# A change to a kernel

A Trainium2 kernel in raw Bass. Each change is traced through the code before it is run; then its result is given, and at the end why.

## The inputs

From the reference program:

~~~python
kernel_name = 'mk_recurrent_d4_jaxref_r8_a13bc9'
~~~

The reference program's inputs, by name, type and shape:

~~~text
L0_attn_x: float32 [4, 1024, 128]
L0_attn_fwd_in_proj_w: float32 [548, 128]
L0_attn_fwd_conv_w: float32 [288, 1, 4]
L0_attn_fwd_conv_b: float32 [288]
L0_attn_fwd_dt_bias: float32 [4]
L0_attn_fwd_A_log: float32 [4]
L0_attn_fwd_Dp: float32 [4]
L0_attn_fwd_norm_w: float32 [256]
L0_attn_fwd_out_proj_w: float32 [128, 256]
L0_attn_bwd_in_proj_w: float32 [548, 128]
L0_attn_bwd_conv_w: float32 [288, 1, 4]
L0_attn_bwd_conv_b: float32 [288]
L0_attn_bwd_dt_bias: float32 [4]
L0_attn_bwd_A_log: float32 [4]
L0_attn_bwd_Dp: float32 [4]
L0_attn_bwd_norm_w: float32 [256]
L0_attn_bwd_out_proj_w: float32 [128, 256]
L0_attn_layer_out_proj_w: float32 [128, 256]
L0_attn_layer_scale: float32 [128]
L0_ffn_w_fc: float32 [512, 128]
L0_ffn_b_fc: float32 [512]
L0_ffn_w_proj: float32 [128, 512]
L0_ffn_b_proj: float32 [128]
L1_attn_w_in: float32 [128, 384]
L1_attn_b_in: float32 [384]
L1_attn_w_out: float32 [128, 128]
L1_attn_b_out: float32 [128]
L1_ffn_W1: float32 [512, 128]
L1_ffn_b1: float32 [512]
L1_ffn_W2: float32 [128, 512]
L1_ffn_b2: float32 [128]
L1_ffn_scale: float32 []
L2_attn_Wqkv: float32 [128, 384]
L2_attn_bqkv: float32 [384]
L2_attn_Wproj: float32 [128, 128]
L2_attn_bproj: float32 [128]
L2_ffn_router_w: float32 [32, 128]
L2_ffn_router_bias: float32 [32]
L2_ffn_gate_w: float32 [32, 128, 128]
L2_ffn_up_w: float32 [32, 128, 128]
L2_ffn_down_w: float32 [32, 128, 128]
L2_ffn_sgate_w: float32 [512, 128]
L2_ffn_sup_w: float32 [512, 128]
L2_ffn_sdown_w: float32 [128, 512]
L3_attn_Wq: float32 [128, 128]
L3_attn_bq: float32 [128]
L3_attn_Wk: float32 [128, 128]
L3_attn_bk: float32 [128]
L3_attn_Wv: float32 [128, 128]
L3_attn_bv: float32 [128]
L3_attn_Wo: float32 [128, 128]
L3_attn_bo: float32 [128]
L3_ffn_W1: float32 [8, 128, 512]
L3_ffn_b1: float32 [8, 512]
L3_ffn_W2: float32 [8, 512, 128]
L3_ffn_b2: float32 [8, 128]
L3_ffn_Wr: float32 [128, 8]
L3_ffn_br: float32 [8]
~~~

## The kernel

This version passes the check below. Parts that the changes do not touch are left out, as marked.

~~~python
from contextlib import ExitStack, contextmanager
import math
import numpy as np
import concourse.bass as bass
from concourse import mybir
F32 = mybir.dt.float32
BF16 = mybir.dt.bfloat16
U32 = mybir.dt.uint32
ALU = mybir.AluOpType
ACT = mybir.ActivationFunctionType
X = mybir.AxisListType.X
P = 128
D = 128
BATCH, T = 4, 1024
NT = T // P
HALF = 512
# ... lines 17 to 19 left out
MH, MP, MS = 4, 64, 16
INNER = MH * MP
SLOT = 32
XB = INNER + MS
CONV = INNER + 2 * MS
HID = 512
QB = 32
QBITS = 3
EXP_MASK = 0x7F800000
ROUND = 1.5 * 2.0 ** (23 - QBITS)
NH, DH = 16, 8
GH = 4
NG = NH // GH
# ... lines 33 to 38 stand in the diff
CH = HID // P
def bcast(ap, n):
    return ap.unsqueeze(len(ap.shape)).to_broadcast([*ap.shape, n])
def build(nc, a, out):
    with ExitStack() as ctx:
        build_program(nc, a, out, ctx)
def build_program(nc, a, out, ctx):
    sems = []
    sem_scope = [ctx]
    def sem(name):
        s = sem_scope[0].enter_context(nc.semaphore(name))
        sems.append(s)
# ... lines 51 to 62 left out
    def sb(c, name, shape, dt=F32):
        return c.enter_context(nc.sbuf_tensor(name, shape, dt))
    def ps(c, name, shape, dt=F32):
        return c.enter_context(nc.psum_tensor(name, shape, dt))
    def linker(eng, s):
        n = [0]
        def link(ins):
            n[0] += 1
            ins.then_inc(s, 1)
# ... lines 72 to 83 left out
    def cols(half):
        return xT[:, half * HALF:(half + 1) * HALF]
    def tile_cols(ap, t):
        return ap[:, t * P:(t + 1) * P]
    W = {}
    load_list = []
    def weight(name, shape, dt=F32):
        W[name] = sb(ctx, "w_" + name, shape, dt)
        load_list.append((W[name], a[name]))
        return W[name]
    for name, shape in (
        ("wz", [P, 2, INNER]), ("wdt", [P, 2, SLOT]),
        ("dt_bias", [2 * SLOT, 1]), ("cb_xb", [1, 2 * XB]), ("cb_b", [MS, 2]), ("cb_c", [P, 2]),
        ("sel_head", [2 * SLOT, 2 * MH * P]), ("sel_group", [2 * SLOT, 2 * P]), ("block_mask", [P, INNER]),
# ... lines 98 to 105 left out
        ("head_mask", [P, D]), ("head_ones", [P, NH]),
# ... lines 107 to 110 left out
    weight("mask_q", [P, P], BF16)
    ident8 = sb(ctx, "ident8", [P, NT, P])
    wtap = sb(ctx, "wtap", [P, 2, TAPS, CONV])
    wtap_c = sb(ctx, "wtap_c", [P, 2, TAPS, MH * SLOT])
    wcomb = sb(ctx, "wcomb", [P, 2, 2, D])
    skip = sb(ctx, "skip", [P, 2, MH, P])
    neg_a = sb(ctx, "neg_a", [2 * SLOT, 1])
    wfc_q = sb(ctx, "wfc_q", [P, HID], BF16)
# ... lines 119 to 126 stand in the diff
        link(dve.tensor_reduce(amax, v, X, ALU.max, apply_absolute_value=True))
        link(dve.tensor_scalar(amax, amax, 2.0 ** -126, None, ALU.max))
        link(dve.tensor_scalar(fill.bitcast(U32), amax.bitcast(U32), EXP_MASK, None, ALU.bitwise_and))
        link(dve.tensor_scalar(fill, fill, ROUND, None, ALU.mult))
        link(dve.tensor_tensor(tmp.rearrange("p (g k) -> p g k", k=QB), v, bcast(fill, QB), ALU.add))
        return dve.tensor_tensor(dst.rearrange("p (g k) -> p g k", k=QB),
                                 tmp.rearrange("p (g k) -> p g k", k=QB), bcast(fill, QB), ALU.subtract)
    def prepare():
        with ExitStack() as c:
# ... lines 136 to 142 left out
            alog = sb(c, "alog", [2 * SLOT, 1])
            ea = sb(c, "ea", [2 * SLOT, 1])
# ... lines 145 to 155 left out
            psw = ps(c, "psw", [P, 2, 2, D])
            pst = ps(c, "pst", [P, 2, HID], BF16)
            psc = ps(c, "psc", [1, E3 * D])
            psb = ps(c, "psb", [P, D])
            loaded, dve_step, filled, ready, exped = (sem("p_" + n) for n in ("loaded", "dve_step", "filled", "ready", "exped"))
            evac, stored = sem("p_evac"), sem("p_stored")
# ... lines 162 to 164 left out
            with nc.Block() as block:
                @block.sync
                def _(sp):
# ... lines 168 to 173 left out
                    sp.dma_start(negc_dram.rearrange("(o e) d -> o e d", o=1), l3_negc[:]).then_inc(stored, 16)
                    sp.wait_ge(stored, 16)
# ... lines 176 to 189 left out
                def _(dve):
# ... lines 191 to 196 left out
                    for e in range(2):
                        dve.tensor_tensor(wtap[:, e], cw[:, e], wx[:, e].unsqueeze(1).to_broadcast([P, TAPS, CONV]), ALU.mult)
                        last = dve.tensor_tensor(skip[:, e], ident[:].unsqueeze(1).to_broadcast([P, MH, P]),
                                                 bcast(dp[:, e * MH:(e + 1) * MH], P), ALU.mult)
                    link(last)
                    for e in range(2):
                        for h in range(MH):
                            last = dve.tensor_copy(wtap_c[:, e, :, h * SLOT:h * SLOT + MS], wtap[:, e, :, XB:CONV])
# ... lines 205 to 220 left out
                def _(pe):
# ... lines 222 to 231 left out
                    for e in range(E3):
                        for m in range(CH):
                            pe.matmul(psc[:, e * D:(e + 1) * D], rb1[:, e, m:m + 1], w2[:, e, m], start=m == 0, stop=m == CH - 1)
                            last = pe.matmul(psb[:], rb1[:, e, m:m + 1].to_broadcast([P, P]), w2[:, e, m],
                                             start=False, stop=e == E3 - 1 and m == CH - 1)
                    last.then_inc(evac, 1)
    def layer_norm(name, reverse=None, load=None):
        with ExitStack() as c:
# ... lines 240 to 242 left out
            psx = ps(c, name + "psx", [P, T])
            step, sumsq, std, normed, turned, loaded, kept = (
                sem(name + n) for n in ("step", "sumsq", "std", "normed", "turned", "loaded", "kept"))
            total, nmean, ss, sd, rstd = (st[:, i] for i in range(5))
            with nc.Block() as block:
# ... lines 248 to 268 left out
                def _(act):
# ... lines 270 to 272 left out
                    act.copy(xT, psx[:]).then_inc(kept, 1)
# ... lines 274 to 359 left out
    def scan_direction(d, src, dt_tok, da_z, da_first, s_dir):
        n = f"m{d}_"
        with ExitStack() as c:
# ... lines 363 to 391 left out
            with nc.Block() as block:
                @block.tensor
                def _(pe):
                    for i, (kind, k, _) in enumerate(jobs):
                        if i >= len(ring):
                            pe.wait_ge(*freed[i - len(ring)])
                        slot = ring[i % len(ring)]
# ... lines 399 to 424 left out
                    def scores(t):
# ... lines 426 to 430 left out
                        slot = ring[t % len(ring)]
# ... lines 432 to 470 left out
                def _(act):
                    for i, (kind, k, who) in enumerate(jobs):
# ... lines 473 to 475 left out
                        slot = ring[i % len(ring)]
                        flat = slot[:].rearrange("p a b -> p (a b)")
                        if kind == "first":
                            ins = act.copy(e_sb[:], flat)
                        elif kind == "b":
                            ins = act.activation(bT[:], flat[0:MS], ACT.Silu, bias=W["cb_b"][:, d:d + 1])
                        elif kind == "c":
                            ins = act.activation(cT[:], flat, ACT.Silu, bias=W["cb_c"][:, d:d + 1])
                        elif kind == "z":
                            ins = act.activation(zs[:, k], flat, ACT.Silu)
                        else:
                            ins = act.activation(xb[:, 2 * k:2 * k + 2], slot[:, :, 0:XB], ACT.Silu)
                        ins.then_inc(evac, 1)
# ... lines 489 to 491 left out
                def _(dve):
# ... lines 493 to 507 left out
                    for t in range(NT):
                        slot = ring[t % len(ring)]
# ... lines 510 to 514 left out
                        if t == 0:
                            dve.tensor_tensor(state[:, 0], slot[:, 0, P:P + INNER], W["block_mask"][:], ALU.mult).then_inc(st_s, 1)
# ... lines 517 to 531 left out
                def _(pool):
# ... lines 533 to 545 left out
                    for t in range(NT):
                        last = pool.tensor_tensor(bw[:, t, :, 0:MS], xb[:, t, INNER:XB].unsqueeze(1).to_broadcast([P, MH, MS]),
# ... lines 548 to 554 left out
    def quantised_ffn():
        with ExitStack() as c:
# ... lines 557 to 568 left out
            psq = ps(c, "f0_psq", [P, T], BF16)
            psh = ps(c, "f0_psh", [P, 2, HID])
            pst = ps(c, "f0_pst", [P, 2, 2 * HID], BF16)
            pso = ps(c, "f0_pso", [P, NT, D])
# ... lines 573 to 575 left out
            with nc.Block() as block:
# ... lines 577 to 636 left out
                def _(act):
                    act.wait_ge(turned, 1)
                    act.copy(xqT[:], psq[:]).then_inc(xq_s, 1)
                    for t in range(NT + 2):
# ... lines 641 to 645 left out
                        if t >= 2:
                            act.wait_ge(hturned, t - 1)
                            if t >= 4:
                                act.wait_ge(out_s, t - 3)
                            act.copy(hqT[:, t % 2], pst[:, t % 2, 0:HID]).then_inc(hqT_s, 1)
                    act.wait_ge(out_s, NT)
                    act.activation(gate[:], pso[:], ACT.Silu).then_inc(gate_s, 1)
    def attention(layer):
        alibi = layer == 1
        n = f"a{layer}_"
# ... lines 656 to 666 stand in the diff
                parts = [sb(c, n + f"parts{i}", [P, PARTS, T], BF16) for i in range(2)]
                ring = [ps(c, f"{n}qring{i}", [P, 2, HALF]) for i in range(4)]
                made, v_out, formed, step, cut, rest, stored = (
                    sem(n + s) for s in ("made", "v_out", "formed", "step", "cut", "rest", "stored"))
                jobs = [0, 1, "v"] if alibi else [0, 3, 1, 4, "v"]
                with nc.Block() as block:
                    @block.tensor
                    def _(pe):
                        for i, job in enumerate(jobs):
                            slot = ring[i % 4]
                            if i >= 4:
                                pe.wait_ge(formed, 1)
                            if job == "v":
                                for t in range(NT):
                                    to = slot[:, t // 4, (t % 4) * P:(t % 4 + 1) * P]
                                    pe.matmul(to, tile_cols(xT, t), wqkv[:, 2 * D:3 * D], start=True, stop=False)
                                    last = pe.matmul(to, ones_row[:], bv[:], start=False, stop=True)
                            else:
                                for k in range(2):
                                    last = pe.matmul(slot[:, k], wqkv[:, job * D:(job + 1) * D], cols(k), start=True, stop=True)
                            last.then_inc(made, 1)
                    @block.vector
                    def _(dve):
                        link = linker(dve, step)
                        for i in range(2):
                            if alibi:
# ... lines 693 to 706 left out
                    def _(act):
                        for i in range(2):
                            act.wait_ge(formed, i + 1)
                            act.copy(parts[i][:, 0], f[i][:]).then_inc(cut, 1)
                            act.wait_ge(rest, 2 * i + 1)
                            act.copy(parts[i][:, 1], g[i][:]).then_inc(cut, 1)
                        act.wait_ge(made, len(jobs))
                        v = ring[(len(jobs) - 1) % 4]
                        act.copy(v_aug[:, :, :, 0:DH], v[:].rearrange("p a (t h e) -> p (a t) h e", t=NT // 2, h=NH)).then_inc(v_out, 1)
                    @block.gpsimd
# ... lines 717 to 722 stand in the diff
                            pool.wait_ge(cut, 2 * i + 2)
                            pool.tensor_tensor(parts[i][:, 2], g[i][:], parts[i][:, 1], ALU.subtract).then_inc(rest, 1)
                    @block.sync
# ... lines 726 to 738 stand in the diff
                mparts = sb(c, n + "mparts", [P, PARTS, GH * NT], BF16)
# ... lines 740 to 748 stand in the diff
                ring_made, ring_freed, m_ready, st_made, exped, pv_done, o_made, o_evac, step = (
                    sem(n + s) for s in ("ring_made", "ring_freed", "m_ready", "st_made", "exped", "pv_done",
                                         "o_made", "o_evac", "astep"))
                def max_events(g):
                    ev = [("max", g, h, qi, piece) for qi in range(NT) for piece in range(1 + qi // 4) for h in range(GH)]
                    return ev + [("turn_max", g)]
                order = max_events(0)
                for g in range(NG):
# ... lines 757 to 773 stand in the diff
                    order.remove(("turn_out", g, 1))
                    at = order.index(("scores", g + 1, 0, 2, 0))
                    order.insert(at, ("turn_out", g, 1))
                ring_kinds = ("max", "turn_max", "turn_out")
                ring_order = [e for e in order if e[0] in ring_kinds]
                ring_at = {e: i for i, e in enumerate(ring_order)}
                score_at = {e: i for i, e in enumerate(e for e in order if e[0] == "scores")}
                value_at = {e: i for i, e in enumerate(e for e in order if e[0] == "values")}
                def span(ch, j):
                    return max(0, j * P - ch * HALF)
                with nc.Block() as block:
                    @block.sync
                    def _(sp):
                        def load(g):
# ... lines 788 to 804 stand in the diff
                            sp.wait_ge(m_stored[g], 16)
                            sp.dma_start(qa[g % NQ][max_rows:rows].rearrange("s h t -> s (h t)"),
                                         m_parts_dram[g % 2].rearrange("(s r) t -> s (r t)", s=PARTS)).then_inc(m_loaded[g], 16)
                        for g in range(min(NQ, NG)):
                            load(g)
                        for g in range(NG):
                            load_max(g)
                            if NQ <= g + 2 < NG:
# ... lines 813 to 834 stand in the diff
                            elif kind == "turn_max":
                                pe.wait_ge(m_ready, g + 1)
                                pe.transpose(slot[:].bitcast(BF16)[0:PARTS * GH * NT, 0:P],
                                             mparts[:].rearrange("p s r -> p (s r)"), identb[:]).then_inc(ring_made, 1)
                            elif kind == "scores":
                                _, _, ch, j, pair = e
                                s = score_at[e]
                                if (ch, j, pair) == (0, 0, 0):
# ... lines 843 to 845 left out
                                lo = span(ch, j)
                                diag = j >= 4 * ch
                                for k in range(2):
                                    h = 2 * pair + k
                                    to = sring[s % 2][:, k]
                                    ins = pe.matmul(to[:, lo:HALF], ka[g % NQ][:, h, j * P:(j + 1) * P],
                                                    qa[g % NQ][:, h, ch * HALF + lo:(ch + 1) * HALF], start=True, stop=not diag)
                                    if diag:
                                        ins = pe.matmul(to[:, lo:lo + P], identb[:], W["mask_t"][:], start=False, stop=True)
                                ins.then_inc(st_made, 1)
                            elif kind == "values":
                                _, _, ch, j = e
# ... lines 858 to 868 stand in the diff
                            else:
                                _, _, ch = e
                                chunk = 2 * g + ch
                                pe.wait_ge(o_evac, chunk + 1)
                                for k in range(4):
                                    ins = pe.transpose(slot[:, k * P:(k + 1) * P], osb[:, chunk % 2, k * P:(k + 1) * P], ident[:])
                                ins.then_inc(ring_made, 1)
                    @block.scalar
                    def _(act):
                        for e in order:
                            if e[0] == "scores":
                                _, g, ch, j, pair = e
                                s = score_at[e]
                                v = value_at[("values", g, ch, j)]
                                act.wait_ge(st_made, s + 1)
                                if pair == 0 and v >= NP_:
                                    act.wait_ge(pv_done, v - NP_ + 1)
                                lo = span(ch, j)
                                act.activation(prob[:, v % NP_, 2 * pair:2 * pair + 2, lo:HALF], sring[s % 2][:, :, lo:HALF],
                                               ACT.Exp).then_inc(exped, 1)
                            elif e[0] == "values" and e[3] == 4 * e[2] + 3:
                                chunk = 2 * e[1] + e[2]
# ... lines 891 to 903 stand in the diff
                                _, _, h, qi, piece = e
                                width = min((qi + 1) * P, (piece + 1) * HALF) - piece * HALF
                                dve.tensor_reduce(mpart[:, g % 2, h, qi, piece:piece + 1], slot[:, 0:width], X, ALU.max).then_inc(ring_freed, 1)
                                if (h, qi, piece) == (GH - 1, NT - 1, 1):
                                    dve.wait_ge(ring_freed, r + 1)
                                    neg, rest = mneg[:, 0], mneg[:, 1]
                                    link(dve.tensor_reduce(neg, mpart[:, g % 2].rearrange("p h q s -> p (h q) s"), X, ALU.max))
# ... lines 911 to 915 left out
                            elif e[0] == "turn_max":
                                dve.tensor_copy(mT[:, g % 2], slot[:].bitcast(BF16)[0:PARTS * GH * NT, 0:P]).then_inc(ring_freed, 1)
                            else:
                                ch = e[2]
                                o = slot[:].rearrange("p (b h s) -> p b h s", b=4, h=GH)
                                link(dve.reciprocal(rden[:, ch], o[:, :, :, DH]))
                                dve.tensor_tensor(att[:, 4 * ch:4 * ch + 4, g * GH * DH:(g + 1) * GH * DH].rearrange("p b (h e) -> p b h e", h=GH),
                                                  o[:, :, :, 0:DH], bcast(rden[:, ch], DH), ALU.mult).then_inc(ring_freed, 1)
            project_out(n, att, W[f"l{layer}_wo"], W[f"l{layer}_bo"])
    def project_out(n, att, wo, bo):
        with ExitStack() as c:
            attT = sb(c, n + "attT", [P, T])
            ps1 = ps(c, n + "po_turn", [P, T])
            ps2 = ps(c, n + "po_out", [P, NT, D])
            turned, kept, done, stored = (sem(n + "po_" + s) for s in ("turned", "kept", "done", "stored"))
            with nc.Block() as block:
                @block.tensor
                def _(pe):
                    for t in range(NT):
                        ins = pe.transpose(ps1[:, t * P:(t + 1) * P], att[:, t], ident[:])
                    ins.then_inc(turned, 1)
                    pe.wait_ge(kept, 1)
                    for t in range(NT):
                        pe.matmul(ps2[:, t], attT[:, t * P:(t + 1) * P], wo[:], start=True, stop=False)
                        ins = pe.matmul(ps2[:, t], ones_row[:], bo[:], start=False, stop=True)
                    ins.then_inc(done, 1)
                @block.scalar
                def _(act):
                    act.wait_ge(turned, 1)
                    act.copy(attT[:], ps1[:]).then_inc(kept, 1)
                    act.wait_ge(done, 1)
                    act.copy(s_att[:], ps2[:]).then_inc(stored, 1)
    def lora_ffn():
        with ExitStack() as c:
            rows = sb(c, "f1_rows", [1, 16, D])
# ... lines 951 to 956 left out
            psw = ps(c, "f1_psw", [P, 2, HID])
            psh = [ps(c, f"f1_psh{i}", [P, T]) for i in range(2)]
            pso = ps(c, "f1_pso", [P, NT, D])
            loaded, scaled, outer, w_s, up, gelu_s, out_s, gate_s, step = (
                sem("f1_" + n) for n in ("loaded", "scaled", "outer", "w_s", "up", "gelu_s", "out_s", "gate_s", "step"))
            with nc.Block() as block:
                @block.sync
                def _(sp):
                    sp.dma_start(rows[:], xn[1:17, 0:1]).then_inc(loaded, 16)
                @block.vector
                def _(dve):
                    link = linker(dve, step)
                    dve.wait_ge(loaded, 16)
                    dve.tensor_scalar(even[:], rows[:, 0:16:2], W["l1_scale"][:], None, ALU.mult).then_inc(scaled, 1)
# ... lines 971 to 977 left out
                def _(pe):
                    pe.wait_ge(scaled, 1)
                    for e in range(4):
                        pe.matmul(psw[:, 0, e * P:(e + 1) * P], rows[:, 2 * e + 1], even[:, e], start=True, stop=True)
                    for r in range(CH):
                        for e in range(4):
                            ins = pe.matmul(psw[:, 1, r * P + e * 32:r * P + (e + 1) * 32], rows[:, 9 + 2 * e], even[:, 4 + e, r:D:CH],
                                            start=True, stop=True)
                    ins.then_inc(outer, 1)
                    pe.wait_ge(w_s, 2)
                    for m in range(CH):
                        if m >= 2:
                            pe.wait_ge(gelu_s, m - 1)
                        for k in range(2):
                            ins = pe.matmul(psh[m % 2][:, k * HALF:(k + 1) * HALF], w1[:, m * P:(m + 1) * P], cols(k), start=True, stop=True)
                        ins.then_inc(up, 1)
                    pe.wait_ge(gelu_s, CH)
                    for t in range(NT):
                        pe.matmul(pso[:, t], ones_row[:], W["l1_b2"][:], start=True, stop=False)
                        for m in range(CH):
                            ins = pe.matmul(pso[:, t], hT[:, m, t * P:(t + 1) * P], w2[:, m], start=False, stop=m == CH - 1)
                    ins.then_inc(out_s, 1)
# ... lines 1000 to 1013 left out
    def first_max(dve, link, probs, rank, n_e, eq, top, hot):
        rank_b = rank[:].unsqueeze(1).to_broadcast([P, NT, n_e])
# ... lines 1016 to 1020 left out
    def route(n, router, rbias, rank, n_e, finish):
        with ExitStack() as c:
# ... lines 1023 to 1030 left out
            with nc.Block() as block:
                @block.tensor
                def _(pe):
                    for t in range(NT):
                        pe.matmul(psl[:, t], tile_cols(xT, t), router[:], start=True, stop=False)
                        ins = pe.matmul(psl[:, t], ones_row[:], rbias[:], start=False, stop=True)
                    ins.then_inc(made, 1)
# ... lines 1038 to 1047 left out
    def topk_experts():
        n = "e2_"
        NE = E2 + SHARED
        with ExitStack() as c0:
# ... lines 1052 to 1068 left out
            with ExitStack() as c:
# ... lines 1070 to 1072 left out
                part = sb(c, n + "part", [P, 2, 4, D])
                acc = sb(c, n + "acc", [P, NT, D])
# ... lines 1075 to 1086 left out
                with nc.Block() as block:
# ... lines 1088 to 1097 left out
                    def _(pe):
                        def down(s, k):
                            wait(pe, h_ready, s + 1)
                            wait(pe, dn_freed, s - 1)
                            for t in range(4):
                                ins = pe.matmul(psd[k % 2][:, t], h[:, k % 2, t * P:(t + 1) * P], w[(k // 2) % 2][:, 2], start=True, stop=True)
                            ins.then_inc(dn_made, 1)
                        def steps(it):
# ... lines 1106 to 1120 left out
                    def _(act):
                        def steps(it):
# ... lines 1123 to 1131 left out
                        act.activation(acc[:], acc[:], ACT.Silu).then_inc(gate_s, 1)
                    @block.vector
                    def _(dve):
                        def weigh(s, e, k):
# ... lines 1136 to 1139 left out
                            dve.tensor_tensor(part[:, k % 2], psd[k % 2][:], bcast(wt, D), ALU.mult).then_inc(dn_freed, 1)
                        def steps(it):
# ... lines 1142 to 1155 left out
                    def _(pool):
                        def steps(it):
# ... lines 1158 to 1164 left out
                        pool.memset(acc[:], 0.0).then_inc(zeroed, 1)
# ... lines 1166 to 1169 left out
    def linear_attention():
        n = "a3_"
        with ExitStack() as c0:
            att = sb(c0, n + "att", [P, NT, D])
            with ExitStack() as c:
# ... lines 1175 to 1187 left out
                with nc.Block() as block:
# ... lines 1189 to 1192 left out
                    def _(pe):
# ... lines 1194 to 1201 left out
                        for t in range(NT):
                            ins = pe.matmul(pskv[:], qk[:, t, D:2 * D], v[:, t], start=t == 0, stop=t == NT - 1)
                        ins.then_inc(kv_s, 1)
                        for t in range(NT):
                            ins = pe.transpose(psq[:, t * P:(t + 1) * P], qk[:, t, 0:D], ident[:])
                        ins.then_inc(turned, 1)
                        pe.wait_ge(kvb_s, 1)
                        pe.wait_ge(kept, 1)
                        for p2 in range(NT // 2):
                            if p2 >= 2:
                                pe.wait_ge(y_out, p2 - 1)
                            for k in range(2):
                                t = 2 * p2 + k
                                ins = pe.matmul(psy[p2 % 2][:, k, 0:D + NH], qT[:, t * P:(t + 1) * P], kv[:], start=True, stop=True)
                            ins.then_inc(y_s, 1)
                    @block.vector
                    def _(dve):
# ... lines 1219 to 1228 left out
                        for p2 in range(NT // 2):
                            dve.wait_ge(y_s, p2 + 1)
# ... lines 1231 to 1238 left out
                    def _(act):
                        for t in range(NT):
                            act.wait_ge(freed, t + 1)
                            act.copy(v[:, t, 0:D], ring[t % 2][:, 2 * D:3 * D]).then_inc(v_out, 1)
# ... lines 1243 to 1245 left out
                        act.copy(qT[:], psq[:]).then_inc(kept, 1)
            project_out(n, att, W["l3_wo"], W["l3_bo"])
    def top1_experts(x_out):
        n = "e3_"
        with ExitStack() as c0:
# ... lines 1251 to 1255 left out
            with ExitStack() as c:
# ... lines 1257 to 1260 left out
                part = sb(c, n + "part", [P, 2, 4, D])
                acc = sb(c, n + "acc", [P, NT, D])
# ... lines 1263 to 1266 left out
                up_made, relu_s, dn_made, dn_freed, summed, zeroed, gate_s, step, stored, updated = (
                    sem(n + s) for s in ("up_made", "relu_s", "dn_made", "dn_freed", "summed", "zeroed", "gate_s", "step", "stored", "updated"))
# ... lines 1269 to 1274 left out
                with nc.Block() as block:
                    @block.sync
                    def _(sp):
# ... lines 1278 to 1288 left out
                        sp.dma_start(x_out, x[:]).then_inc(stored, 16)
                        sp.wait_ge(stored, 16)
                    @block.tensor
                    def _(pe):
                        def down(s, k):
                            wait(pe, relu_s, (s + 1) * CH)
                            wait(pe, dn_freed, s - 1)
                            for t in range(4):
                                pe.matmul(psd[k % 2][:, t], ones_row[:], negc[(k // 2) % 2][:],
                                          start=True, stop=False)
                                for m in range(CH):
                                    ins = pe.matmul(psd[k % 2][:, t], h[:, k % 2, m, t * P:(t + 1) * P], w2[(k // 2) % 2][:, m],
                                                    start=False, stop=m == CH - 1)
                            ins.then_inc(dn_made, 1)
                        def steps(it):
# ... lines 1304 to 1313 left out
                        steps(0)
                        with pe.Fori(1, ITERS) as it:
                            steps(it)
                        down(LAST - 1, PER - 1)
                    @block.scalar
                    def _(act):
                        def steps(it):
# ... lines 1321 to 1328 left out
                        steps(0)
                        with act.Fori(1, ITERS) as it:
                            steps(it)
                        act.wait_ge(summed, LAST)
                        act.activation(acc[:], acc[:], ACT.Silu).then_inc(gate_s, 1)
                    @block.vector
                    def _(dve):
                        def weigh(s, e, k):
# ... lines 1337 to 1340 left out
                            dve.tensor_tensor(part[:, k % 2], psd[k % 2][:], bcast(wt, D), ALU.mult).then_inc(dn_freed, 1)
                        def steps(it):
                            for k in range(PER):
                                weigh(it * PER + k, it * 2 + k // 2, k)
                        steps(0)
                        with dve.Fori(1, ITERS) as it:
                            steps(it)
                        dve.wait_ge(gate_s, 1)
                        gate_steps(dve, linker(dve, step), acc, prod).then_inc(updated, 1)
                    @block.gpsimd
                    def _(pool):
                        def steps(it):
                            for k in range(PER):
# ... lines 1354 to 1357 left out
                                pool.tensor_tensor(acc[:, 4 * half:4 * half + 4], acc[:, 4 * half:4 * half + 4], part[:, k % 2], ALU.add
                                                   ).then_inc(summed, 1)
                        pool.tensor_copy(acc[:], l3_base[:].unsqueeze(1).to_broadcast([P, NT, D])).then_inc(zeroed, 1)
                        pool.wait_ge(zeroed, 1)
                        steps(0)
                        with pool.Fori(1, ITERS) as it:
                            steps(it)
# ... lines 1365 to 1382 left out
def constants():
    f4, bf = np.float32, mybir.dt.np(BF16)
    c = {"ident": np.eye(P, dtype=f4)}
    sel_head = np.zeros((2 * SLOT, 2, MH, P), f4)
    sel_group = np.zeros((2 * SLOT, 2, MH, SLOT), f4)
    block = np.zeros((MH, SLOT, MH, MP), f4)
    for h in range(MH):
        block[h, :, h] = 1
        for d in range(2):
            sel_head[d * SLOT + h, d, h] = 1
            sel_group[d * SLOT + h, d, h] = 1
    c["sel_head"], c["sel_group"] = sel_head.reshape(2 * SLOT, -1), sel_group.reshape(2 * SLOT, -1)
    c["block_mask"] = block.reshape(P, INNER)
    at = np.arange(P)
    c["mask_q"] = np.where(at[None, :] > at[:, None], NEG, 0.0).astype(bf)
    c["mask_t"] = np.where(at[:, None] > at[None, :], NEG, 0.0).astype(bf)
    start = 2 ** (-2 ** (-(math.log2(NH) - 3)))
    bias = (np.array([start * start ** i for i in range(NH)], f4)[:, None] * np.arange(T, dtype=f4)).astype(f4)
    parts = []
    for _ in range(PARTS):
# ... lines 1403 to 1409 stand in the diff
    c["rope_cos"] = np.tile(np.repeat(np.cos(angle), 2, axis=1).T, (NH, 1)).astype(f4)
    c["rope_sin"] = np.tile((np.repeat(np.sin(angle), 2, axis=1) * np.tile(sign, DH // 2)).T, (NH, 1)).astype(f4)
    c["head_mask"] = (at[:, None] // DH == at[None, :] // DH).astype(f4)
    c["head_ones"] = (at[:, None] // DH == np.arange(NH)[None, :]).astype(f4)
    for n in (E2, E3):
        c[f"rank{n}"] = np.tile(np.arange(n, 0, -1, dtype=f4), (P, 1))
    return c
def layouts(i):
    f4 = np.float32
    both = ("fwd", "bwd")
    def m(name):
        return [np.asarray(i[f"L0_attn_{d}_{name}"]) for d in both]
    def pad(v, n):
        w = np.zeros((n, *v.shape[1:]), f4)
# ... lines 1424 to 1429 left out
    a["wdt"] = np.stack([pad(w[:, INNER + CONV:].T, SLOT).T for w in proj], 1)
# ... lines 1431 to 1434 left out
    a["cb_c"] = np.stack([np.tile(pad(v[XB:], SLOT), MH) for v in conv_b], 1)
    a["dt_bias"] = np.concatenate([pad(v, SLOT) for v in m("dt_bias")])[:, None]
    a["alog"] = np.concatenate([pad(v, SLOT) for v in m("A_log")])[:, None]
# ... lines 1438 to 1477 left out
def kernel(**inputs):
# ... lines 1479 to 1484 left out
    aps = {k: nc.dram_tensor("in_" + k, v.shape, mybir.dt.from_np(v.dtype), kind="ExternalInput").ap() for k, v in host.items()}
    out = nc.dram_tensor("out", (BATCH, T, D), F32, kind="ExternalOutput").ap()
# ... lines 1487 to 1489 left out
~~~

## The check

Each version is built for the chip and then run in the instruction-level simulator with its race detector on. The run must end, and the outputs must be finite and agree with the reference within bounds. A version can fail by a data race, a semaphore race, a deadlock, NaN or inf, wrong values, a read of memory that it has not written, or a refusal by the build. The simulator fills memory that was never written with NaN and refuses most reads of bytes that still belong to an earlier tile. The race detector takes semaphore waits and drains, with what follows from them, as order. Queue order serves between TensorE's matmuls and transposes, except in the row-tile case below; on another engine it does not order a compute instruction's write after an earlier compute instruction's read, whatever the distance. It also counts as data races, when nothing orders them, two engines on one PSUM bank and 32-partition quadrant, reads included; two matmuls from different row tiles of one tiling mode into one bank and quadrant; and two Pool instructions in which different Q7 cores both read or both write the same 16 partitions, the cores being counted from each operand's start partition. A wait on an engine's compute instruction covers its earlier compute instructions. Most reads of SBUF or PSUM bytes last written under another tensor's name are refused, padding included.

## Change 1, to the kernel above

~~~diff
--- before.py
+++ after.py
@@ -33,6 +33,7 @@
 PARTS = 3
 PAIRS = PARTS * PARTS
 QK_ROWS = PAIRS * DH
+QK_PAD = 96
 NEG = -1.0e30
 E2, TOPK, SHARED = 32, 4, 4
 E3 = 8
@@ -119,8 +120,8 @@
     wpr_q = sb(ctx, "wpr_q", [P, CH, D], BF16)
     l3_base = sb(ctx, "l3_base", [P, D])
     negc_dram = nc.dram_tensor("negc_dram", [E3, D], F32, kind="Internal").ap()
-    q_parts_dram = nc.dram_tensor("q_parts_dram", [PARTS, P, T], BF16, kind="Internal").ap()
-    k_parts_dram = nc.dram_tensor("k_parts_dram", [PARTS, P, T], BF16, kind="Internal").ap()
+    q_parts_dram = nc.dram_tensor("q_parts_dram", [PARTS, DH, NH, T], BF16, kind="Internal").ap()
+    k_parts_dram = nc.dram_tensor("k_parts_dram", [PARTS, DH, NH, T], BF16, kind="Internal").ap()
     m_parts_dram = nc.dram_tensor("m_parts_dram", [2, PARTS * GH * NT, P], BF16, kind="Internal").ap()
     def quantise(dve, link, src, amax, fill, tmp, dst):
         v = src.rearrange("p (g k) -> p g k", k=QB)
@@ -656,11 +657,14 @@
         rope = not alibi
         max_rows = QK_ROWS + (PARTS if alibi else 0)
         rows = max_rows + PARTS
+        NQ = 3
         scale = 1.0 / math.sqrt(DH)
         wqkv, bv = W[f"l{layer}_wqkv"], W[f"l{layer}_bv"]
         with ExitStack() as c0:
             att = sb(c0, n + "att", [P, NT, D])
             v_aug = sb(c0, n + "v_aug", [P, NT, NH, SLOT])
+            qa = [sb(c0, f"{n}qa{i}", [QK_PAD, GH, T], BF16) for i in range(NQ)]
+            ka = [sb(c0, f"{n}ka{i}", [QK_PAD, GH, T], BF16) for i in range(NQ)]
             with ExitStack() as c:
                 f = [sb(c, n + f"f{i}", [P, T]) for i in range(2)]
                 g = [sb(c, n + f"g{i}", [P, T]) for i in range(2)]
@@ -717,6 +721,8 @@
                     def _(pool):
                         pool.memset(v_aug[:, :, :, DH + 1:], 0.0)
                         pool.memset(v_aug[:, :, :, DH:DH + 1], 1.0)
+                        for buf in qa + ka:
+                            pool.memset(buf[2 * SLOT:QK_PAD].rearrange("r h t -> r (h t)").bitcast(F32), 0.0)
                         for i in range(2):
                             pool.wait_ge(cut, 2 * i + 1)
                             pool.tensor_tensor(g[i][:], f[i][:], parts[i][:, 0], ALU.subtract).then_inc(rest, 1)
@@ -726,13 +732,12 @@
                     def _(sp):
                         for i, dram in enumerate((q_parts_dram, k_parts_dram)):
                             sp.wait_ge(rest, 2 * i + 2)
-                            sp.dma_start(dram.rearrange("s p t -> p s t"), parts[i][:]).then_inc(stored, 16)
-                        sp.wait_ge(stored, 32)
+                            for s in range(PARTS):
+                                sp.dma_start(dram[s].rearrange("e h t -> h e t"), parts[i][:, s]).then_inc(stored, 16)
+                        sp.wait_ge(stored, 2 * PARTS * 16)
             with ExitStack() as c:
-                NQ = 3
-                qa = [sb(c, f"{n}qa{i}", [rows, GH, T], BF16) for i in range(NQ)]
-                ka = [sb(c, f"{n}ka{i}", [rows, GH, T], BF16) for i in range(NQ)]
                 NP_ = 3
+                NR = 3
                 prob = sb(c, n + "prob", [P, NP_, GH, HALF])
                 mpart = sb(c, n + "mpart", [P, 2, GH, NT, 2])
                 mneg = sb(c, n + "mneg", [P, 2, GH * NT])
@@ -740,9 +745,9 @@
                 mT = sb(c, n + "mT", [PARTS * GH * NT, 2, P], BF16)
                 osb = sb(c, n + "osb", [P, 2, HALF])
                 rden = sb(c, n + "rden", [P, 2, NT // 2, GH])
-                qring = [ps(c, f"{n}mx{i}", [P, HALF]) for i in range(2)]
+                qring = [ps(c, f"{n}mx{i}", [P, HALF]) for i in range(NR)]
                 sring = [ps(c, f"{n}st{i}", [P, 2, HALF]) for i in range(2)]
-                acc = [ps(c, f"{n}acc{i}", [P, HALF]) for i in range(2)]
+                acc = ps(c, f"{n}acc", [P, HALF])
                 qk_loaded = [sem(f"{n}qk_loaded{i}") for i in range(NG)]
                 m_stored = [sem(f"{n}m_stored{i}") for i in range(NG)]
                 m_loaded = [sem(f"{n}m_loaded{i}") for i in range(NG)]
@@ -757,17 +762,17 @@
                     ahead = max_events(g + 1) if g + 1 < NG else []
                     key_steps = [(ch, j) for ch in range(2) for j in range(4 * ch + 4)]
                     total, done = len(ahead), 0
+                    steps = 2 * len(key_steps)
                     for s, (ch, j) in enumerate(key_steps):
-                        order += [("scores", g, ch, j, pair) for pair in range(2)]
-                        goal = min(total, -(-total * (s + 1) // (len(key_steps) - 2)))
-                        order += ahead[done:goal]
-                        done = goal
+                        for pair in range(2):
+                            order.append(("scores", g, ch, j, pair))
+                            goal = min(total, -(-total * (2 * s + pair + 1) // (steps - 4)))
+                            order += ahead[done:goal]
+                            done = goal
                         if s:
                             order.append(("values", g, *key_steps[s - 1]))
-                        if s and key_steps[s - 1] == (0, 3):
-                            late = ("turn_out", g, 0)
                         if s == 6:
-                            order.append(late)
+                            order.append(("turn_out", g, 0))
                     order += [("values", g, *key_steps[-1])]
                     order.append(("turn_out", g, 1))
                 for g in range(NG - 1):
@@ -788,17 +793,17 @@
                             if g >= NQ:
                                 sp.wait_ge(exped, 24 * (g - NQ + 1))
                             i = g % NQ
-                            hs = slice(g * GH * DH, (g + 1) * GH * DH)
+                            hs = slice(g * GH, (g + 1) * GH)
                             for p1 in range(PARTS):
-                                for p2 in range(PARTS):
-                                    r = (p1 * PARTS + p2) * DH
-                                    for buf, dram, part in ((qa, q_parts_dram, p1), (ka, k_parts_dram, p2)):
-                                        sp.dma_start(buf[i][r:r + DH], dram[part, hs].rearrange("(h e) t -> e h t", e=DH)
-                                                     ).then_inc(qk_loaded[g], 16)
+                                r = slice(p1 * PARTS * DH, (p1 + 1) * PARTS * DH)
+                                for buf, parts in ((qa, q_parts_dram[p1:p1 + 1, :, hs].to_broadcast([PARTS, DH, GH, T])),
+                                                   (ka, k_parts_dram[:, :, hs])):
+                                    sp.dma_start(buf[i][r], parts).then_inc(qk_loaded[g], 16)
                             if alibi:
                                 sp.dma_start(qa[i][QK_ROWS:max_rows], a["ones_rows"]).then_inc(qk_loaded[g], 16)
                                 sp.dma_start(ka[i][QK_ROWS:max_rows], a["alibi"][:, g * GH:(g + 1) * GH]).then_inc(qk_loaded[g], 16)
                             sp.dma_start(ka[i][max_rows:rows], a["ones_rows"]).then_inc(qk_loaded[g], 16)
+                            sp.dma_start(qa[i][max_rows:rows], a["zero_rows"]).then_inc(qk_loaded[g], 16)
                         def load_max(g):
                             sp.wait_ge(ring_freed, ring_at[("turn_max", g)] + 1)
                             sp.dma_start(m_parts_dram[g % 2], mT[:, g % 2]).then_inc(m_stored[g], 16)
@@ -813,22 +818,22 @@
                                 load(g + 2)
                     @block.tensor
                     def _(pe):
-                        n_qk = 2 * PAIRS + (3 if alibi else 1)
+                        n_qk = 2 * PARTS + (4 if alibi else 2)
                         for e in order:
                             kind, g = e[0], e[1]
                             if kind in ring_kinds:
                                 r = ring_at[e]
-                                slot = qring[r % 2]
-                                if r >= 2:
-                                    pe.wait_ge(ring_freed, r - 1)
+                                slot = qring[r % NR]
+                                if r >= NR:
+                                    pe.wait_ge(ring_freed, r - NR + 1)
                             if kind == "max":
                                 _, _, h, qi, piece = e
                                 if (h, qi, piece) == (0, 0, 0):
                                     pe.wait_ge(qk_loaded[g], 16 * n_qk)
                                 lo, hi = piece * HALF, min((qi + 1) * P, (piece + 1) * HALF)
                                 last_piece = piece == qi // 4
-                                ins = pe.matmul(slot[:, 0:hi - lo], qa[g % NQ][0:max_rows, h, qi * P:(qi + 1) * P],
-                                                ka[g % NQ][0:max_rows, h, lo:hi], start=True, stop=not last_piece)
+                                ins = pe.matmul(slot[:, 0:hi - lo], qa[g % NQ][:, h, qi * P:(qi + 1) * P],
+                                                ka[g % NQ][:, h, lo:hi], start=True, stop=not last_piece)
                                 if last_piece:
                                     ins = pe.matmul(slot[:, qi * P - lo:hi - lo], identb[:], W["mask_q"][:], start=False, stop=True)
                                 ins.then_inc(ring_made, 1)
@@ -858,11 +863,11 @@
                                 v = value_at[e]
                                 chunk = 2 * g + ch
                                 pe.wait_ge(exped, 2 * (v + 1))
-                                if j == 0 and chunk >= 2:
-                                    pe.wait_ge(o_evac, chunk - 1)
+                                if j == 0 and chunk:
+                                    pe.wait_ge(o_evac, chunk)
                                 lo = span(ch, j)
                                 for h in range(GH):
-                                    ins = pe.matmul(acc[chunk % 2][h * SLOT:(h + 1) * SLOT, lo:HALF], v_aug[:, j, g * GH + h],
+                                    ins = pe.matmul(acc[h * SLOT:(h + 1) * SLOT, lo:HALF], v_aug[:, j, g * GH + h],
                                                     prob[:, v % NP_, h, lo:HALF], start=j == 0, stop=j == 4 * ch + 3,
                                                     skip_group_check=True)
                                 ins.then_inc(pv_done, 1)
@@ -891,13 +896,13 @@
                                 act.wait_ge(pv_done, value_at[e] + 1)
                                 if chunk >= 2:
                                     act.wait_ge(ring_made, ring_at[("turn_out", (chunk - 2) // 2, chunk % 2)] + 1)
-                                act.copy(osb[:, chunk % 2], acc[chunk % 2][:]).then_inc(o_evac, 1)
+                                act.copy(osb[:, chunk % 2], acc[:]).then_inc(o_evac, 1)
                     @block.vector
                     def _(dve):
                         link = linker(dve, step)
                         link(dve.memset(mpart[:], -3.0e38))
                         for r, e in enumerate(ring_order):
-                            slot = qring[r % 2]
+                            slot = qring[r % NR]
                             g = e[1]
                             dve.wait_ge(ring_made, r + 1)
                             if e[0] == "max":
@@ -1403,7 +1408,7 @@
         parts.append(bias.astype(bf))
         bias = bias - parts[-1].astype(f4)
     c["alibi"] = np.stack(parts)
-    c["ones_rows"] = np.ones((PARTS, GH, T), bf)
+    c["ones_rows"], c["zero_rows"] = np.ones((PARTS, GH, T), bf), np.zeros((PARTS, GH, T), bf)
     freq = (1.0 / f4(10000.0) ** (np.arange(0, DH, 2, dtype=f4) / f4(DH))).astype(f4)
     angle = (np.arange(T, dtype=f4)[:, None] * freq).astype(f4)
     sign = np.array([-1, 1], f4)
~~~

### Trace

1. The hunks, in order.
- `QK_PAD = 96` is new.
- `q_parts_dram`, `k_parts_dram` become `[3, 8, 16, 1024]` bf16.
- `qa`, `ka` (3 each) move to scope `c0`, shape `[96, 4, 1024]` bf16; `NQ = 3` moves up.
- First block, Pool: six new memsets on partitions 64 to 95, no semaphore.
- First block, SP: three stores per tensor, `stored` waited at 96.
- `NR = 3`; `qring` has three banks; `acc` is one bank.
- `order`: max events spread per pair; `late` replaced by a literal.
- `load`: 6 part DMAs instead of 18, a broadcast source, a new `zero_rows` DMA into `qa`.
- PE: `n_qk`, ring wait, max matmul over all 96 partitions.
- `values`: wait `o_evac >= chunk`, single `acc`; ACT copy from `acc`; DVE slot `r % NR`.
- Constant `zero_rows`.

2. Space. PSUM, second block: `qring` 3 banks, `sring` 2 × 2, `acc` 1, total 8 of 8. SBUF: six buffers of 4 × 1024 × 2 = 8 KiB, 48 KiB per partition, as before, but now alive in the first block and in `project_out`. The first block adds `f`, `g` 16 KiB and `parts` 12 KiB, against `prob` 24 KiB plus `osb` 4 KiB and smaller tiles in the second. So the first block's total stays under the second's, which has not grown; `project_out` adds only 4 KiB of `attT`.

3. New memsets. `buf[64:96]` flattened is 4096 bf16, 2048 fp32 words per partition. The start is partition 64, and it is SBUF, which GpSimd can write. Does Pool race with itself? The detector counts two Pool instructions whose different cores write the same 16 partitions, cores counted from each operand's start partition. The `v_aug` memsets start at partition 0, so partitions 64 to 79 fall to core 4 and 80 to 95 to core 5. The new memsets start at 64, so by that count the same partitions fall to cores 0 and 1. The sequence is `pool.memset(v_aug[:, :, :, DH:DH + 1], 1.0)` and directly `pool.memset(buf[2 * SLOT:QK_PAD]...)`, with no wait and no increment between them. Both write partitions 64 to 95, through different cores. The rule as stated speaks of partitions, not bytes, so the different tensors do not clear it. The Trainium skill, GPSIMD Engine Reference, states that a core begins the next Pool instruction once its own share is done. The pair fits the rule.

4. Neighbours on the other side. After the memsets comes `pool.wait_ge(cut, 1)`, a wait on ACT's copy, which follows `formed`, not any Pool instruction. Then `pool.tensor_tensor(g[0][:], ...)` writes all 128 partitions from start 0: partitions 64 to 95 through cores 4 and 5, against cores 0 and 1 of the last memsets. Nothing orders these either, a second pair of the same kind. Among the six memsets the start partition is equal, so the cores agree and that group is clean.

5. Stores. `dram[s].rearrange("e h t -> h e t")` is `[16, 8, 1024]`, the source `parts[i][:, s]` is `[128, 1024]`; partition p = 8h + e lands at `[s, e, h]`, 131072 elements each side. The wait `rest >= 2i + 2` covers Pool's write of part 2 and, through `cut`, ACT's parts 0 and 1. Six DMAs give 96 = `2 * PARTS * 16`, the single wait on `stored`. Whether the builder pairs a 3-dim side with a 2-dim side is not printed, and the Trainium skill does not say; it stays an open refusal risk.

6. Loads. For p1 = 0, 1, 2 rows are 0:24, 24:48, 48:72. `qa` row 24·p1 + 8·p2 + e gets q part p1 (broadcast over p2), `ka` gets k part p2: the old pairing. The skill's DMA page allows a source that repeats. Count: 6 part DMAs, plus 2 with alibi, plus ones and zeros: 10 or 8, equal to `2 * PARTS + (4 if alibi else 2)`. Whether `zero_rows` reaches `a` depends on lines 1479 to 1484, left out.

7. Who writes all 96 rows before the first max matmul? With alibi `max_rows` = 75, `rows` = 78; with rope 72 and 75. Rows below `rows` come from `load(g)`, met by `qk_loaded[g] >= 16 * n_qk`. Rows `rows` to 95 come from the memsets. Their order before the second block runs through Pool's later `.then_inc(rest, 1)`, which covers earlier Pool instructions, then `sp.wait_ge(rest, 2 * i + 2)`; SP issues the loads afterwards and PE waits on those loads. That chain also orders the loads' overwrite of rows 64 to `rows`.

8. Max rows of `qa`. The max matmul reads zeros times ones, adding 0. `load_max(g)` overwrites them after `ring_freed >= ring_at[turn_max] + 1`, which follows DVE's reduces of every max matmul of g and lies after `qk_loaded[g]`. For g = 3, buffer 0: SP's order is `load_max(0)`, `load_max(1)`, `load(3)`; `exped >= 24` means all 24 score events of group 0 are done, so zeros replace the old maxima after their last reader.

9. `order`. Max events: qi 0 to 3 give 16, qi 4 to 7 give 32, plus `turn_max`: 49. `steps` = 24, divisor 20. s = 0: goals 3 and 5. s = 4: 23 and 25. s = 9, pair 1: 49. All are placed by s = 9. `("turn_out", g, 0)` at s = 6 is what `late` held from s = 4.

10. Ring. r = 3 waits `ring_freed >= 1`, DVE's read of r = 0, slot 0; r = 48 waits 46, event 45, slot 0. Each ring event increments `ring_freed` once, so the slot is free before PE rewrites it.

11. Single `acc`. Chunk 1, `values(0,1,0)` at s = 5, waits `o_evac >= 1`; ACT copies after `pv_done` of `values(0,0,3)`, earlier in `order`. Chunk 2 waits `o_evac >= 2`; that copy has no `ring_made` wait. The copy of chunk 2 waits `turn_out(0,0)`, issued at s = 6 of group 0; chunk 3's waits `turn_out(0,1)`, moved before `scores(1,0,2,0)`. Chunk 7 waits 7 likewise. Every wait points backwards in `order`, so no cycle forms, and ACT's bank read ends before PE's `start=True`.

12. Weighing. Counts, ring, `acc`, coverage and values trace clean. First met, on every schedule, is the pair of step 3 in the first attention layer's first block: the `v_aug` memsets and the memsets from partition 64 write the same partitions through different cores, unordered, with step 4's pair behind it. Below that rank the DMA shape pairing of step 5, and the chance that the detector demands more overlap than partitions. The forecast is a data race on Pool.

Verdict before the run: it fails with a data race (chance of passing: 17 in 100).

### Result

The version failed with a data race.

~~~text
RaceCondition: Serialization hazard (Pool instruction with Q7 core 4 writing SBUF partitions 64-79 then Pool instruction with Q7 core 0 writing SBUF partitions 64-79): the earlier instruction is Pool instruction #76 and engine Pool is only synchronized with Pool instructions through #74 when the current instruction issues; two Q7 cores both reading, or both writing, the same 16 SBUF partitions at the same time can corrupt data and hang the Pool engine (seen on trn2 hardware). Make the Pool engine wait for the earlier instruction's completion before it issues the current one.
Earlier instruction:
I-1793 :  PL Memset out=[dt.float32@a1_v_aug_set+8:[[4096, 128], [32, 128]]] mode=Const constant=1065353216 
Current instruction:
I-1794 :  PL Memset out=[dt.float32@a1_qa0_set+131072:[[2048, 32], [1, 2048]]] mode=Const constant=0 
~~~

## Trying a fix

Step 3 found it: #76 is the `v_aug` memset of 1.0, core 4 on partitions 64-79, and the current instruction is the `a1_qa0` memset starting at partition 64, core 0. Sync reaches only #74. The repair must also clear step 4's pair; starting the padding memsets at partition 0 does both.

~~~diff
--- before.py
+++ after.py
@@ -723,5 +723,5 @@
                         pool.memset(v_aug[:, :, :, DH:DH + 1], 1.0)
                         for buf in qa + ka:
-                            pool.memset(buf[2 * SLOT:QK_PAD].rearrange("r h t -> r (h t)").bitcast(F32), 0.0)
+                            pool.memset(buf[:].rearrange("r h t -> r (h t)").bitcast(F32), 0.0)
                         for i in range(2):
                             pool.wait_ge(cut, 2 * i + 1)
~~~

With every operand of this Pool block starting at partition 0, partitions 64 to 95 always belong to cores 4 and 5, against both neighbours. Rows 0 to 63 are now zeroed too, but SP loads them only after `rest`, whose increments follow the memsets, so the later writes are ordered. Space and counts stay the same. The remaining risk is a fault later in the kernel, in the single `acc`, the three-slot ring or the loads, which the first one hid; those traced clean. Chance of passing: 86 in 100.

The patched version passed the check.

The patched version passed in the simulator and was not run on a chip. The pass confirms that one start partition for these Pool operands removes the refused pair, with no wait added. That cures the fault and keeps every other part of the change. It gives up the narrow memset: the loads overwrite the zeros it now also writes to rows 0 to 63. Step 4's pair was never reported, so no run tested its cure alone.

## Why change 1 failed

The rule that decides the case comes from the check's description: two Pool instructions that nothing orders may not both read, or both write, the same 16 partitions through different Q7 cores, counted from each operand's start partition. Here both write. Different tensors do not clear it. Before the change, the two `v_aug` memsets and the later `pool.tensor_tensor` all started at partition 0, so each block of partitions kept its core. The message says that the hazard was seen on trn2 hardware; this kernel was not run on a chip.

The trace in hindsight. Step 3 decided it and holds. Step 2 summed only printed tiles, step 5 left the DMA shape pairing open, and step 6 rested on left-out lines for `zero_rows`; the patched version, differing in one memset line, settles all three for the build and simulator. The doubt in step 12 is settled: shared partitions suffice, across different tensors. Step 4's second pair was never reached by a run, and the patched version lacks it.

To carry over. When a change adds or moves a Pool instruction, changes where its operand starts, or drops a wait between two, compute the Q7 core for each 16-partition block from each operand's start partition. Compare reads with reads and writes with writes against the other Pool instructions that nothing orders against it, even on other tensors.
